# Earlier transposes on TensorE, and reordered residual, gain and output-add work on VectorE, in the per-group pipeline

A Trainium2 kernel in raw Bass, reviewed for correctness before it was run.

## The reference

~~~python
import numpy as np
import jax
import jax.numpy as jnp
def _softmax(x, axis=-1):
    return jax.nn.softmax(x, axis=axis)
def _gelu(x):
    return jax.nn.gelu(x, approximate=True)
def _silu(x):
    return jax.nn.silu(x)
def _sigmoid(x):
    return jax.nn.sigmoid(x)
def _layernorm(x, axis=-1, eps=1e-5):
    m = jnp.mean(x, axis=axis, keepdims=True)
    v = jnp.var(x, axis=axis, keepdims=True)
    return (x - m) / jnp.sqrt(v + eps)
def _scatter_add(tgt, idx, src, axis=0):
    return tgt.at[idx].add(src)
def _segment_sum(src, seg, n):
    return jax.ops.segment_sum(src, seg, n)
kernel_name = 'mk_conv_preact_d1_conv_nchw512_f99206'
def setup_inputs(seed: int = 0):
    np.random.seed(seed)
    _w = jnp.asarray
    def _rec_inputs():
        import jax
        import jax.numpy as jnp
        _gk = jax.random.key(seed)
        x = -8.268e-05 + 0.9999 * jax.random.normal(jax.random.fold_in(_gk, 1), (32, 512, 56, 56), jnp.float32)
        return x
    x = _rec_inputs()
    def _L0_conv_setup():
        import jax, jax.numpy as jnp
        import numpy as np
        N, C, H, W = (32, 512, 56, 56)
        M = 4
        CM = C // M
        K1 = 5
        K2 = 3
        P2 = 512 // 2
        def _dw_conv(f, kern, dil, pad):
            n, cm, h, w = f.shape
            fr = f.reshape(1, n * cm, h, w)
            kr = kern.reshape(n * cm, 1, kern.shape[-2], kern.shape[-1])
            o = jax.lax.conv_general_dilated(fr, kr, window_strides=(1, 1), padding=[(pad, pad), (pad, pad)], rhs_dilation=(dil, dil), feature_group_count=n * cm, dimension_numbers=('NCHW', 'OIHW', 'NCHW'))
            return o.reshape(n, cm, h, w)
        key = jax.random.key(seed)
        ks = jax.random.split(key, 13)
        s = lambda i, shape: jax.random.normal(ks[i], shape, jnp.float32) * 0.05
        return dict(x=jax.random.normal(ks[0], (N, C, H, W), jnp.float32), W_conv=s(1, (CM, C)), b_conv=s(2, (CM,)), wk=s(3, (K1 * K1,)), bk=s(4, (K1 * K1,)), wck=s(5, ()), bck=s(6, ()), wk2=s(7, (K2 * K2,)), bk2=s(8, (K2 * K2,)), wck2=s(9, ()), bck2=s(10, ()), W_fuse=s(11, (P2, CM)), b_fuse=s(12, (P2,)))
    _L0_conv_all = _L0_conv_setup()
    _L0_conv_in = {k: v for k, v in _L0_conv_all.items() if k in ('W_conv', 'b_conv', 'wk', 'bk', 'wck', 'bck', 'wk2', 'bk2', 'wck2', 'bck2', 'W_fuse', 'b_fuse', )}
    del _L0_conv_all
    return {
        "x": x,
        "L0_conv_W_conv": _L0_conv_in["W_conv"],
        "L0_conv_b_conv": _L0_conv_in["b_conv"],
        "L0_conv_wk": _L0_conv_in["wk"],
        "L0_conv_bk": _L0_conv_in["bk"],
        "L0_conv_wck": _L0_conv_in["wck"],
        "L0_conv_bck": _L0_conv_in["bck"],
        "L0_conv_wk2": _L0_conv_in["wk2"],
        "L0_conv_bk2": _L0_conv_in["bk2"],
        "L0_conv_wck2": _L0_conv_in["wck2"],
        "L0_conv_bck2": _L0_conv_in["bck2"],
        "L0_conv_W_fuse": _L0_conv_in["W_fuse"],
        "L0_conv_b_fuse": _L0_conv_in["b_fuse"],
    }
def reference(x, L0_conv_W_conv, L0_conv_b_conv, L0_conv_wk, L0_conv_bk, L0_conv_wck, L0_conv_bck, L0_conv_wk2, L0_conv_bk2, L0_conv_wck2, L0_conv_bck2, L0_conv_W_fuse, L0_conv_b_fuse):
    import jax
    import jax.numpy as jnp
    def _L0_conv_ref(x, W_conv, b_conv, wk, bk, wck, bck, wk2, bk2, wck2, bck2, W_fuse, b_fuse):
        import jax, jax.numpy as jnp
        import numpy as np
        N, C, H, W = (32, 512, 56, 56)
        M = 4
        CM = C // M
        K1 = 5
        K2 = 3
        P2 = 512 // 2
        def _dw_conv(f, kern, dil, pad):
            n, cm, h, w = f.shape
            fr = f.reshape(1, n * cm, h, w)
            kr = kern.reshape(n * cm, 1, kern.shape[-2], kern.shape[-1])
            o = jax.lax.conv_general_dilated(fr, kr, window_strides=(1, 1), padding=[(pad, pad), (pad, pad)], rhs_dilation=(dil, dil), feature_group_count=n * cm, dimension_numbers=('NCHW', 'OIHW', 'NCHW'))
            return o.reshape(n, cm, h, w)
        f = jax.nn.relu(jnp.einsum('nchw,oc->nohw', x, W_conv) + b_conv[None, :, None, None])
        g = jax.nn.relu(x.mean((2, 3)) @ W_conv.T + b_conv)
        kern1 = ((g[:, :, None] * wk + bk) * wck + bck).reshape(N, CM, K1, K1)
        kern2 = ((g[:, :, None] * wk2 + bk2) * wck2 + bck2).reshape(N, CM, K2, K2)
        o1 = _dw_conv(f, kern1, dil=1, pad=(K1 - 1) // 2)
        o2 = _dw_conv(f, kern2, dil=2, pad=2)
        y1 = jnp.einsum('nchw,oc->nohw', o1, W_fuse) + b_fuse[None, :, None, None]
        y2 = jnp.einsum('nchw,oc->nohw', o2, W_fuse) + b_fuse[None, :, None, None]
        return jnp.concatenate([y1, y2], axis=1)
    def _gn(v, G=32, eps=1e-5):
        B_, C_, H_, W_ = v.shape
        g = v.reshape(B_, G, C_ // G, H_, W_)
        m = jnp.mean(g, axis=(2, 3, 4), keepdims=True)
        s = jnp.var(g, axis=(2, 3, 4), keepdims=True)
        return ((g - m) / jnp.sqrt(s + eps)).reshape(v.shape)
    def _ln_c(v, eps=1e-6):
        m = jnp.mean(v, axis=1, keepdims=True)
        s = jnp.var(v, axis=1, keepdims=True)
        return (v - m) / jnp.sqrt(s + eps)
    def _ln_t(v, eps=1e-5):
        m = jnp.mean(v, axis=-1, keepdims=True)
        s = jnp.var(v, axis=-1, keepdims=True)
        return (v - m) / jnp.sqrt(s + eps)
    def _to_tokens(v):
        B_, C_, H_, W_ = v.shape
        return v.reshape(B_, C_, H_ * W_).transpose(0, 2, 1)
    def _from_tokens(t, like):
        B_, C_, H_, W_ = like.shape
        return t.transpose(0, 2, 1).reshape(B_, C_, H_, W_)
    x = x + _L0_conv_ref(_gn(x), L0_conv_W_conv, L0_conv_b_conv, L0_conv_wk, L0_conv_bk, L0_conv_wck, L0_conv_bck, L0_conv_wk2, L0_conv_bk2, L0_conv_wck2, L0_conv_bck2, L0_conv_W_fuse, L0_conv_b_fuse)
    return x
_drawn_inputs = setup_inputs
def setup_inputs(seed=0):
    import zlib
    import numpy as np
    out = dict(_drawn_inputs(seed))
    spreads = {}
    factors = {'L0_conv_b_conv': 3.98,
     'L0_conv_wk': 64.0,
     'L0_conv_bk': 39.633,
     'L0_conv_wk2': 200.0,
     'L0_conv_bk2': 200.0}
    for name, (base, spread) in spreads.items():
        noise = np.random.default_rng([zlib.crc32(name.encode()), seed]).standard_normal(out[name].shape)
        drawn = base * np.exp(spread * noise) if base else spread * noise
        out[name] = jnp.asarray(drawn.astype(out[name].dtype))
    for name, factor in factors.items():
        out[name] = (out[name] * factor).astype(out[name].dtype)
    return out
~~~

## The kernel before

This version passed the check below.

~~~python
from contextlib import ExitStack
import concourse.bass as bass
from concourse import mybir
ALU = mybir.AluOpType
ACT = mybir.ActivationFunctionType
AX = mybir.AxisListType
F32 = mybir.dt.float32
F32R = mybir.dt.float32r
F16 = mybir.dt.float16
U32 = mybir.dt.uint32
P = 128
N, C, H, W = 32, 512, 56, 56
CM = 128
CT = C // P
CPG = 16
EPS = 1e-5
K1, K2 = 5, 3
HALO = 2
HW = H * W
GROUP_ROWS = 8
GROUPS = H // GROUP_ROWS
CHUNK = GROUP_ROWS * W
BAND_ROWS = GROUP_ROWS // 2
BAND = BAND_ROWS * W
TILE_ROWS, TILE_COLS = 4, 28
TILE = TILE_ROWS * TILE_COLS
ROW_BLOCKS = GROUP_ROWS // TILE_ROWS
COL_BLOCKS = W // TILE_COLS
TILES = ROW_BLOCKS * COL_BLOCKS
WIN_ROWS = TILE_ROWS + 2 * HALO
WIN_COLS = TILE_COLS + 2 * HALO
WIN = WIN_ROWS * WIN_COLS
RING = 2 * GROUPS
AHEAD = RING - 1
CHUNKS = N * GROUPS
Y_BANK = (0, 1, 2, 0)
Y_BANK_BAND = (1, 2)
Y_START = 1
BN = 6
Y_STEP = CT
Y_EDGE = CT // 2
Y_IMAGE = Y_STEP * (GROUPS - 1) + 2 * Y_EDGE
O_IMAGE = 2 * GROUPS
VAR_AT, PAIR_AT, GAIN_AT = 2 * CT, 16, P
NORM_STEPS = 10
ODD, EVEN, TAIL = range(3)
SPLIT = 2.0 ** 11
TOP = 2.0 ** 14
XN_MAX = (CPG * HW) ** 0.5
XN_MEAN_MAX = CPG ** 0.5
TINY = 2.0 ** -60
def window(q):
    left, right = TILE_COLS * q - HALO, TILE_COLS * (q + 1) + HALO
    lo, hi = max(left, 0), min(right, W)
    return lo, hi, lo - left, hi - left
def share(b, band_row):
    top = TILE_ROWS * b - HALO
    lo, hi = max(top, band_row), min(top + WIN_ROWS, band_row + BAND_ROWS)
    return lo - band_row, lo - top, hi - lo
def build(nc, x, w_conv, b_conv, wk, bk, wck, bck, wk2, bk2, wck2, bck2, w_fuse, b_fuse, out):
    x_chunks = x.rearrange("n (t p) h w -> n p t (h w)", p=P)
    out_chunks = out.rearrange("n (t p) h w -> n p t (h w)", p=P)
    with ExitStack() as ctx:
        def sb(name, shape, dt=F32):
            return ctx.enter_context(nc.sbuf_tensor(name, shape, dt))
        def bank(name):
            return ctx.enter_context(nc.psum_tensor(name, [P, 512], F32))
        def sem(name):
            return ctx.enter_context(nc.semaphore(name))
        x_ring = sb("x_ring", [P, CT, RING * CHUNK])
        x_hi = sb("x_hi", [P, CT, CHUNK], F32R)
        x_lo = sb("x_lo", [P, CT, CHUNK], F32R)
        f_row = sb("f_row", [P, COL_BLOCKS, ROW_BLOCKS * TILE])
        gft = sb("gft", [P, TILES * CM])
        gain_rows = sb("gain_rows", [P, CM])
        gain_diag = sb("gain_diag", [P, CM])
        scaled_shift = sb("scaled_shift", [P, WIN])
        ft_hi = sb("ft_hi", [P, 2, 2, TILES * CM], F16)
        ft_lo = sb("ft_lo", [P, 2, 2, TILES * CM], F16)
        o_hi = sb("o_hi", [P, 3, 2, BAND], F32R)
        o_lo = sb("o_lo", [P, 3, 2, BAND], F32R)
        band_hi = sb("band_hi", [P, 2, 2, WIN], F16)
        band_lo = sb("band_lo", [P, 2, 2, WIN], F16)
        band_hi_down = sb("band_hi_down", [P, 2, 2, WIN], F16)
        band_f32 = sb("band_f32", [P, 2, 2, WIN])
        shifts = sb("shifts", [P, WIN_ROWS + 2 * HALO, WIN_COLS + 2 * HALO])
        wconv_raw = sb("wconv_raw", [P, C])
        wfuse_raw = sb("wfuse_raw", [P, 2, CM])
        wconv_t = sb("wconv_t", [P, CT, CM])
        wn = sb("wn", [P, CT, CM])
        wn_hi = sb("wn_hi", [P, CT, CM], F32R)
        wn_lo = sb("wn_lo", [P, CT, CM], F32R)
        wfuse_t = sb("wfuse_t", [P, 2, P])
        wfuse_hi = sb("wfuse_hi", [P, 2, P], F32R)
        wfuse_lo = sb("wfuse_lo", [P, 2, P], F32R)
        ident = sb("ident", [P, P])
        group_avg = sb("group_avg", [P, P])
        ones = sb("ones", [P, P])
        T1, T2 = K1 * K1, K2 * K2
        KC = 2 * T1 + 2 * T2 + 4
        taps_row = sb("taps_row", [1, KC])
        taps = sb("taps", [P, KC])
        tap_coef = sb("tap_coef", [P, 2, T1 + T2])
        bconv = sb("bconv", [P, 1])
        bfuse = sb("bfuse", [P, 2])
        stats = sb("stats", [P, CT, GROUPS * BN])
        chan = sb("chan", [P, CT, 2])
        grp = sb("grp", [P, CT, 2])
        dev = sb("dev", [P, CT])
        dev2 = sb("dev2", [P, CT])
        var = sb("var", [P, CT])
        std = sb("std", [P, CT])
        rstd = sb("rstd", [P, CT])
        newton = sb("newton", [P, CT])
        rvec = sb("rvec", [P, CT])
        shift_pair = sb("shift_pair", [P, CT, 2])
        wsq = sb("wsq", [P, C])
        wnorm2 = sb("wnorm2", [P, C // CPG])
        wnorm = sb("wnorm", [P, C // CPG])
        wreach = sb("wreach", [P, 1])
        babs = sb("babs", [P, 1])
        bound = sb("bound", [P, 4])
        tap_abs = sb("tap_abs", [P, 2, T1 + T2])
        f_scale = sb("f_scale", [P, 1])
        tap_scale = sb("tap_scale", [P, 1])
        o_scale = sb("o_scale", [P, 1])
        bias_f = sb("bias_f", [P, 1])
        gain = sb("gain", [P, 1])
        odd_bank = bank("odd_bank")
        even_bank = bank("even_bank")
        f_bank = bank("f_bank")
        ft_bank = bank("ft_bank")
        y_bank = [bank("y_bank0"), bank("y_bank1"), bank("y_bank2")]
        small_bank = bank("small_bank")
        def band_view(b):
            return b[:, 0:2 * BAND].rearrange("p (k r w) -> p k r w", k=2, w=W)
        odd_v, even_v = band_view(odd_bank), band_view(even_bank)
        def band_columns(b):
            return b[:, 0:2 * BAND].rearrange("p (k n) -> p k n", k=2)
        first_loaded = [sem(f"first_loaded{k}") for k in range(GROUPS)]
        x_loaded = sem("x_loaded")
        y_stored = sem("y_stored")
        params_loaded = sem("params_loaded")
        masks_zeroed = sem("masks_zeroed")
        masks_ready = sem("masks_ready")
        setup_mm = sem("setup_mm")
        wconv_ready = sem("wconv_ready")
        wfuse_ready = sem("wfuse_ready")
        wnorm2_ready = sem("wnorm2_ready")
        wnorm_ready = sem("wnorm_ready")
        bands_ready = sem("bands_ready")
        dve_chain = sem("dve_chain")
        norm_step = sem("norm_step")
        stats_done = sem("stats_done")
        chan_ready = sem("chan_ready")
        grp_done = sem("grp_done")
        dev_ready = sem("dev_ready")
        var_ready = sem("var_ready")
        std_ready = sem("std_ready")
        pair_ready = sem("pair_ready")
        pair_done = sem("pair_done")
        wn_ready = sem("wn_ready")
        bias_ready = sem("bias_ready")
        gain_ready = sem("gain_ready")
        gain_done = sem("gain_done")
        gain_rows_ready = sem("gain_rows_ready")
        coef_ready = sem("coef_ready")
        bands2_step = sem("bands2_step")
        bands2_ready = sem("bands2_ready")
        xh_ready = sem("xh_ready")
        xl_ready = sem("xl_ready")
        f_done = sem("f_done")
        f_ready = sem("f_ready")
        t_done = sem("t_done")
        gft_ready = sem("gft_ready")
        fth_ready = sem("fth_ready")
        ftl_ready = sem("ftl_ready")
        odd_done = sem("odd_done")
        even_done = sem("even_done")
        oh_ready = sem("oh_ready")
        ol_ready = sem("ol_ready")
        y_done = sem("y_done")
        y_added = sem("y_added")
        block = ctx.enter_context(nc.Block())
        def slot(n):
            return (n % 2) * HW
        def group_no(n, j):
            return GROUPS * n + j
        def odd_split(n, j):
            return O_IMAGE * n + 2 * j + 2
        def even_split(n, j):
            return O_IMAGE * n + 2 * j + 1
        def y_no(n, j, t):
            return Y_IMAGE * n + Y_STEP * (j - 1) + Y_EDGE + t + 1
        def y_first(n, t):
            return Y_IMAGE * n + t + 1
        def loaded(n, j):
            return 16 * (group_no(n, j) - GROUPS + 1)
        @block.sync
        def _(sp):
            def load(n, j, signal):
                at = (GROUPS * n + j) * CHUNK
                sp.dma_start(x_ring[:, :, at:at + CHUNK],
                             x_chunks[n, :, :, j * CHUNK:(j + 1) * CHUNK]).then_inc(signal, 16)
            load(0, 0, first_loaded[0])
            sp.dma_start(wconv_raw[:, :], w_conv).then_inc(params_loaded, 16)
            sp.dma_start(wfuse_raw[:, :, :], w_fuse.rearrange("(h p) c -> p h c", p=P)).then_inc(params_loaded, 16)
            sp.dma_start(bconv[:, :], b_conv.rearrange("(p a) -> p a", a=1)).then_inc(params_loaded, 16)
            for h in range(2):
                sp.dma_start(bfuse[:, h:h + 1], b_fuse[h * P:(h + 1) * P].rearrange("(p a) -> p a", a=1))\
                    .then_inc(params_loaded, 16)
            at = 0
            for v, size in ((wk, T1), (bk, T1), (wk2, T2), (bk2, T2), (wck, 1), (bck, 1), (wck2, 1), (bck2, 1)):
                sp.dma_start(taps_row[:, at:at + size], v.rearrange("(a n) -> a n", a=1)).then_inc(params_loaded, 16)
                at += size
            for k in range(1, GROUPS):
                load(0, k, first_loaded[k])
            for k in range(GROUPS, AHEAD):
                load(1, k - GROUPS, x_loaded)
                sp.wait_ge(x_loaded, loaded(1, k - GROUPS))
            START = 16 * (AHEAD - GROUPS)
            sp.sem_inc(y_stored, START)
            def store(k, earlier=True):
                n, j = k // GROUPS, k % GROUPS
                if isinstance(k, int) and k == CHUNKS - 1:
                    sp.wait_ge(y_added, Y_START + Y_IMAGE * N)
                else:
                    sp.wait_ge(y_added, Y_START + y_no(n, j + 1, Y_STEP - 1))
                if earlier:
                    sp.wait_ge(y_stored, 16 * k + START)
                    sp.wait_ge(x_loaded, 16 * k + START if loads else START + 16 * (CHUNKS - AHEAD))
                sp.dma_start(out_chunks[n, :, :, bass.ds(j * CHUNK, CHUNK)],
                             x_ring[:, :, bass.ds((k % RING) * CHUNK, CHUNK)]).then_inc(y_stored, 16)
            def load_ahead(k):
                m = k + AHEAD
                sp.dma_start(x_ring[:, :, bass.ds((m % RING) * CHUNK, CHUNK)],
                             x_chunks[m // GROUPS, :, :, bass.ds(m % GROUPS * CHUNK, CHUNK)]).then_inc(x_loaded, 16)
            loads = True
            store(0, earlier=False)
            load_ahead(0)
            with sp.Fori(1, CHUNKS - AHEAD) as k:
                store(k)
                load_ahead(k)
            loads = False
            with sp.Fori(CHUNKS - AHEAD, CHUNKS - 1) as k:
                store(k)
            store(CHUNKS - 1)
            sp.wait_ge(y_stored, START + 16 * CHUNKS)
        @block.gpsimd
        def _(pool):
            pool.memset(ident[:, :], 0.0).then_inc(masks_zeroed, 1)
            pool.memset(shifts[:, :, :], 0.0).then_inc(masks_zeroed, 1)
            pool.memset(group_avg[:, :], 1.0 / CPG).then_inc(masks_zeroed, 1)
            pool.memset(ones[:, :], 1.0).then_inc(masks_ready, 1)
            pool.wait_ge(masks_zeroed, 3)
            pool.affine_select(out=ident[:, :], in_=ident[:, :], compare_op=ALU.not_equal, fill=1.0,
                               base=0, pattern=[[-1, P]], channel_multiplier=1).then_inc(masks_ready, 1)
            inner = shifts[0:TILE, 2 * HALO:2 * HALO + TILE_ROWS, 2 * HALO:2 * HALO + TILE_COLS]
            pool.affine_select(out=inner, in_=inner, compare_op=ALU.not_equal, fill=1.0, base=0,
                               pattern=[[TILE_COLS, TILE_ROWS], [1, TILE_COLS]],
                               channel_multiplier=-1).then_inc(masks_ready, 1)
            ga = group_avg[:, :].rearrange("p (g e) -> p g e", e=CPG)
            pool.affine_select(out=ga, in_=ga, compare_op=ALU.is_ge, fill=0.0, base=0,
                               pattern=[[-CPG, P // CPG], [0, CPG]], channel_multiplier=1).then_inc(masks_zeroed, 1)
            pool.wait_ge(masks_zeroed, 4)
            pool.affine_select(out=ga, in_=ga, compare_op=ALU.is_ge, fill=0.0, base=CPG - 1,
                               pattern=[[CPG, P // CPG], [0, CPG]], channel_multiplier=-1).then_inc(masks_ready, 1)
            def split_x(n, j, at):
                for t in range(CT):
                    pool.wait_ge(xh_ready, CT * group_no(n, j) + t + 1)
                    pool.tensor_tensor(x_lo[:, t, :], x_ring[:, t, bass.ds(at, CHUNK)],
                                       x_hi[:, t, :].bitcast(F32), ALU.subtract).then_inc(xl_ready, 1)
            def image(n, final):
                here, there = pool.snap(slot(n)), pool.snap(slot(n + 1))
                split_x(n, 2, here + 2 * CHUNK)
                with pool.Fori(0, 4) as jj:
                    split_x(n, jj + 3, here + (jj + 3) * CHUNK)
                if not final:
                    split_x(n + 1, 0, there)
                    split_x(n + 1, 1, there + CHUNK)
            split_x(0, 0, 0)
            pool.wait_ge(coef_ready, 1)
            steps = 0
            scaled = scaled_shift[0:TILE, :].rearrange("p (r c) -> p r c", c=WIN_COLS)
            for tap in range(T2):
                dr, dc = 2 * (tap // K2), 2 * (tap % K2)
                view = shifts[0:TILE, dr:dr + WIN_ROWS, dc:dc + WIN_COLS]
                for ab in range(2):
                    acc = band_f32[0:TILE, ab, 1, :].rearrange("p (r c) -> p r c", c=WIN_COLS)
                    coef = tap_coef[0:TILE, ab, T1 + tap:T1 + tap + 1]
                    pool.tensor_scalar(acc if tap == 0 else scaled, view, coef, None, ALU.mult)\
                        .then_inc(bands2_step, 1)
                    steps += 1
                    pool.wait_ge(bands2_step, steps)
                    if tap > 0:
                        ins = pool.tensor_tensor(acc, acc, scaled, ALU.add)
                        ins.then_inc(bands2_step, 1)
                        steps += 1
                        pool.wait_ge(bands2_step, steps)
            pool.memset(scaled_shift[:, 0:1], 0.0).then_inc(bands2_ready, 1)
            split_x(0, 1, CHUNK)
            with pool.Fori(0, N - 1) as n:
                image(n, False)
            image(N - 1, True)
        @block.scalar
        def _(act):
            def root(n):
                act.wait_ge(var_ready, n + 1)
                nc.scalar.activation(std[:, :], var[:, :], ACT.Sqrt).then_inc(std_ready, 1)
            def round_x(at):
                for t in range(CT):
                    nc.scalar.activation(x_hi[:, t, :], x_ring[:, t, bass.ds(at, CHUNK)],
                                         ACT.Copy).then_inc(xh_ready, 1)
            def make_f(g):
                act.wait_ge(f_done, g + 1)
                by_rows = f_bank[:, 0:CHUNK].rearrange("p (r q c) -> p r q c", q=COL_BLOCKS, c=TILE_COLS)
                by_tiles = f_row[:, :, :].rearrange("p q (r c) -> p r q c", c=TILE_COLS)
                nc.scalar.activation(by_tiles, by_rows, ACT.Relu,
                                     bias=bias_f[:, 0:1], scale=f_scale[:, 0:1]).then_inc(f_ready, 1)
            def round_ft(g, parity):
                act.wait_ge(t_done, g + 1)
                nc.scalar.activation(ft_hi[0:TILE, parity, 0, :], ft_bank[0:TILE, :],
                                     ACT.Copy, scale=1.0 / SPLIT).then_inc(fth_ready, 1)
                act.wait_ge(gft_ready, g + 1)
                nc.scalar.activation(ft_hi[0:TILE, parity, 1, :], gft[0:TILE, :],
                                     ACT.Copy, scale=1.0 / SPLIT).then_inc(fth_ready, 1)
            def round_band(b, to):
                nc.scalar.activation(o_hi[:, to, :, :], band_columns(b), ACT.Copy,
                                     scale=o_scale[:, 0:1]).then_inc(oh_ready, 1)
            def step(n, j, parity, here, there, first=False, last=False, norm=None, more=True):
                g = group_no(n, j)
                if not first:
                    act.wait_ge(odd_done, g)
                    round_band(odd_bank, ODD)
                act.wait_ge(even_done, g + 1)
                round_band(even_bank, EVEN)
                if last:
                    if more:
                        act.wait_ge(bias_ready, n + 2)
                        make_f(g + 1)
                    act.wait_ge(odd_done, g + 1)
                    round_band(odd_bank, TAIL)
                    if more:
                        act.wait_ge(x_loaded, loaded(n + 1, 1))
                        round_x(there + CHUNK)
                elif norm is None:
                    make_f(g + 1)
                    round_x(here + (j + 2) * CHUNK)
                else:
                    make_f(g + 1)
                    if norm:
                        act.wait_ge(x_loaded, loaded(n + 1, 0))
                        round_x(there)
                        root(n + 1)
                if more:
                    round_ft(g + 1, parity)
            def image(n, final):
                here, there = act.snap(slot(n)), act.snap(slot(n + 1))
                step(n, 0, 1, here, there, first=True)
                with act.Fori(0, 2) as jj:
                    step(n, 2 * jj + 1, 0, here, there)
                    step(n, 2 * jj + 2, 1, here, there)
                step(n, 5, 0, here, there, norm=not final)
                step(n, 6, 0, here, there, last=True, more=not final)
            act.wait_ge(wnorm2_ready, 1)
            nc.scalar.activation(wnorm[:, :], wnorm2[:, :], ACT.Sqrt).then_inc(wnorm_ready, 1)
            act.wait_ge(first_loaded[0], 16)
            round_x(0)
            root(0)
            act.wait_ge(bias_ready, 1)
            make_f(0)
            act.wait_ge(first_loaded[1], 16)
            round_x(CHUNK)
            round_ft(0, 0)
            with act.Fori(0, N - 1) as n:
                image(n, False)
            image(N - 1, True)
        @block.vector
        def _(dve):
            links = [0]
            def link(ins):
                links[0] += 1
                ins.then_inc(dve_chain, 1)
                dve.wait_ge(dve_chain, links[0])
            nc.vector.memset(newton[:, :], 0.0).then_inc(y_added, Y_START)
            dve.wait_ge(setup_mm, 1)
            link(nc.vector.tensor_copy(taps[:, :], small_bank[:, 0:KC]))
            s = 2 * T1 + 2 * T2
            for at, a0, b0, T, k in ((0, 0, T1, T1, s), (T1, 2 * T1, 2 * T1 + T2, T2, s + 2)):
                nc.vector.tensor_scalar(tap_coef[:, 1, at:at + T], taps[:, a0:a0 + T], taps[:, k:k + 1],
                                        None, ALU.mult)
                link(nc.vector.tensor_scalar(tap_coef[:, 0, at:at + T], taps[:, b0:b0 + T], taps[:, k:k + 1],
                                             taps[:, k + 1:k + 2], ALU.mult, ALU.add))
            link(nc.vector.tensor_tensor(wsq[:, :], wconv_raw[:, :], wconv_raw[:, :], ALU.mult))
            nc.vector.tensor_reduce(wnorm2[:, :], wsq[:, :].rearrange("p (g e) -> p g e", e=CPG),
                                    AX.X, ALU.add).then_inc(wnorm2_ready, 1)
            link(nc.vector.tensor_scalar(babs[:, :], bconv[:, :], -1.0, None, ALU.mult))
            link(nc.vector.tensor_tensor(babs[:, :], babs[:, :], bconv[:, :], ALU.max))
            dve.wait_ge(wnorm_ready, 1)
            link(nc.vector.tensor_reduce(wreach[:, :], wnorm[:, :], AX.X, ALU.add))
            link(nc.vector.tensor_scalar(bound[:, 0:1], wreach[:, :], XN_MEAN_MAX, babs[:, 0:1], ALU.mult, ALU.add))
            link(nc.vector.tensor_scalar(bound[:, 1:2], wreach[:, :], XN_MAX, babs[:, 0:1], ALU.mult, ALU.add))
            link(nc.vector.tensor_scalar(bound[:, 0:1], bound[:, 0:1], 1.0, None, ALU.max))
            link(nc.vector.tensor_scalar(bound[:, 2:3], bound[:, 1:2], bound[:, 0:1], TINY, ALU.mult, ALU.max))
            link(nc.vector.tensor_scalar(tap_abs[:, :, :], tap_coef[:, :, :], -1.0, None, ALU.mult))
            link(nc.vector.tensor_tensor(tap_abs[:, :, :], tap_abs[:, :, :], tap_coef[:, :, :], ALU.max))
            link(nc.vector.tensor_reduce(bound[:, 3:4], tap_abs[:, :, :].rearrange("p a t -> p (a t)"),
                                         AX.X, ALU.max))
            link(nc.vector.tensor_scalar(bound[:, 3:4], bound[:, 3:4], TINY, None, ALU.max))
            link(nc.vector.tensor_scalar(bound[:, 2:4].bitcast(U32), bound[:, 2:4].bitcast(U32), 0x7F800000,
                                         None, ALU.bitwise_and))
            link(nc.vector.reciprocal(bound[:, 0:2], bound[:, 2:4]))
            nc.vector.tensor_scalar(f_scale[:, :], bound[:, 0:1], TOP * SPLIT, None, ALU.mult)
            nc.vector.tensor_scalar(o_scale[:, :], bound[:, 2:3], 1.0 / TOP, bound[:, 3:4], ALU.mult, ALU.mult)
            link(nc.vector.tensor_scalar(tap_scale[:, :], bound[:, 1:2], TOP, None, ALU.mult))
            link(nc.vector.tensor_scalar(o_scale[:, :], o_scale[:, :], 1.0 / TOP, None, ALU.mult))
            nc.vector.tensor_scalar(tap_coef[:, :, :], tap_coef[:, :, :], tap_scale[:, 0:1], None,
                                    ALU.mult).then_inc(coef_ready, 1)
            dve.wait_ge(coef_ready, 1)
            dve.wait_ge(setup_mm, 2)
            nc.vector.tensor_copy(wconv_t[:, :, :],
                                  y_bank[0][:, :].rearrange("p (t o) -> p t o", t=CT)).then_inc(wconv_ready, 1)
            dve.wait_ge(setup_mm, 3)
            link(nc.vector.tensor_copy(wfuse_t[:, :, :], y_bank[1][:, 0:2 * P].rearrange("p (h o) -> p h o", h=2)))
            link(nc.vector.tensor_copy(wfuse_hi[:, :, :], wfuse_t[:, :, :]))
            nc.vector.tensor_tensor(wfuse_lo[:, :, :], wfuse_t[:, :, :], wfuse_hi[:, :, :].bitcast(F32),
                                    ALU.subtract).then_inc(wfuse_ready, 1)
            def channel_stats(at, k, tiles=range(CT)):
                for t in tiles:
                    ins = nc.vector.bn_stats(stats[:, t, bass.ds(BN * k, BN)], x_ring[:, t, bass.ds(at, CHUNK)])
                return ins
            def small(ins, n, k):
                ins.then_inc(norm_step, 1)
                dve.wait_ge(norm_step, NORM_STEPS * n + k)
            def norm_channels(n):
                dve.wait_ge(stats_done, 2 * n + 2)
                nc.vector.memset(newton[:, :], 0.0)
                for t in range(CT):
                    ins = nc.vector.bn_aggr(chan[:, t, :], stats[:, t, :])
                ins.then_inc(chan_ready, 1)
            def norm_deviations(n):
                dve.wait_ge(grp_done, 2 * n + 1)
                small(nc.vector.tensor_copy(grp[:, :, :], small_bank[:, 0:2 * CT].rearrange("p (t s) -> p t s", s=2)),
                      n, 1)
                small(nc.vector.tensor_tensor(dev[:, :], chan[:, :, 0], grp[:, :, 0], ALU.subtract), n, 2)
                nc.vector.tensor_tensor(dev2[:, :], dev[:, :], dev[:, :], ALU.mult).then_inc(dev_ready, 1)
            def norm_variance(n):
                dve.wait_ge(grp_done, 2 * n + 2)
                nc.vector.scalar_tensor_tensor(var[:, :], small_bank[:, VAR_AT:VAR_AT + CT], EPS, grp[:, :, 1],
                                               ALU.add, ALU.add).then_inc(var_ready, 1)
            def norm_factors(n):
                dve.wait_ge(std_ready, n + 1)
                small(nc.vector.reciprocal(rstd[:, :], std[:, :]), n, 3)
                small(nc.vector.tensor_tensor(newton[:, :], rstd[:, :], rstd[:, :], ALU.mult), n, 4)
                small(nc.vector.tensor_tensor(newton[:, :], newton[:, :], var[:, :], ALU.mult), n, 5)
                small(nc.vector.tensor_scalar(newton[:, :], newton[:, :], -0.5, 1.5, ALU.mult, ALU.add), n, 6)
                small(nc.vector.tensor_tensor(rvec[:, :], newton[:, :], rstd[:, :], ALU.mult), n, 7)
                nc.vector.scalar_tensor_tensor(shift_pair[:, :, 0], grp[:, :, 0], -1.0, rvec[:, :],
                                               ALU.mult, ALU.mult)
                nc.vector.tensor_tensor(shift_pair[:, :, 1], dev[:, :], rvec[:, :], ALU.mult).then_inc(pair_ready, 1)
            def norm_weights(n):
                for t in range(CT):
                    ins = nc.vector.tensor_scalar(wn[:, t, :], wconv_t[:, t, :], rvec[:, t:t + 1], None, ALU.mult)
                small(ins, n, 8)
                small(nc.vector.tensor_copy(wn_hi[:, :, :], wn[:, :, :]), n, 9)
                nc.vector.tensor_tensor(wn_lo[:, :, :], wn[:, :, :], wn_hi[:, :, :].bitcast(F32),
                                        ALU.subtract).then_inc(wn_ready, 1)
            def norm_biases(n):
                dve.wait_ge(pair_done, n + 1)
                nc.vector.tensor_scalar(bias_f[:, :], small_bank[:, PAIR_AT:PAIR_AT + 1], bconv[:, 0:1],
                                        f_scale[:, 0:1], ALU.add, ALU.mult).then_inc(bias_ready, 1)
                small(nc.vector.tensor_scalar(gain[:, :], small_bank[:, PAIR_AT + 1:PAIR_AT + 2], bconv[:, 0:1],
                                              0.0, ALU.add, ALU.max), n, 10)
                nc.vector.tensor_scalar(gain_diag[:, :], ident[:, :], gain[:, 0:1], None,
                                        ALU.mult).then_inc(gain_ready, 1)
            def norm_gain(n):
                dve.wait_ge(gain_done, n + 1)
                nc.vector.tensor_copy(gain_rows[:, :], small_bank[:, GAIN_AT:GAIN_AT + CM]).then_inc(gain_rows_ready, 1)
                dve.wait_ge(gain_rows_ready, n + 1)
            for j in range(GROUPS):
                dve.wait_ge(first_loaded[j], 16)
                ins = channel_stats(j * CHUNK, j)
            ins.then_inc(stats_done, 2)
            norm_channels(0)
            norm_deviations(0)
            norm_variance(0)
            norm_factors(0)
            norm_weights(0)
            norm_biases(0)
            norm_gain(0)
            for tap in range(T1):
                dr, dc = tap // K1, tap % K1
                view = shifts[0:TILE, dr:dr + WIN_ROWS, dc:dc + WIN_COLS]
                for ab in range(2):
                    acc = band_f32[0:TILE, ab, 0, :].rearrange("p (r c) -> p r c", c=WIN_COLS)
                    coef = tap_coef[0:TILE, ab, tap:tap + 1]
                    if tap == 0:
                        ins = nc.vector.tensor_scalar(acc, view, coef, None, ALU.mult)
                    else:
                        ins = nc.vector.scalar_tensor_tensor(acc, view, coef, acc, ALU.mult, ALU.add)
                link(ins)
            dve.wait_ge(bands2_ready, 1)
            link(nc.vector.tensor_copy(band_hi[0:TILE, :, :, :], band_f32[0:TILE, :, :, :]))
            nc.vector.tensor_scalar(band_hi_down[0:TILE, :, :, :], band_hi[0:TILE, :, :, :], 1.0 / SPLIT,
                                    None, ALU.mult)
            nc.vector.tensor_tensor(band_lo[0:TILE, :, :, :], band_f32[0:TILE, :, :, :],
                                    band_hi[0:TILE, :, :, :], ALU.subtract).then_inc(bands_ready, 1)
            def rest_of_band(b, to, value):
                dve.wait_ge(oh_ready, value)
                nc.vector.scalar_tensor_tensor(o_lo[:, to, :, :], band_columns(b), o_scale[:, 0:1],
                                               o_hi[:, to, :, :].bitcast(F32),
                                               ALU.mult, ALU.subtract).then_inc(ol_ready, 1)
            def rest_of_ft(g, parity):
                dve.wait_ge(fth_ready, 2 * g + 1)
                gains = gain_rows[0:TILE, :].rearrange("p (a c) -> p a c", a=1).broadcast_to([TILE, TILES, CM])
                nc.vector.scalar_tensor_tensor(ft_lo[0:TILE, parity, 0, :], ft_hi[0:TILE, parity, 0, :], -SPLIT,
                                               ft_bank[0:TILE, :], ALU.mult, ALU.add).then_inc(ftl_ready, 1)
                nc.vector.tensor_tensor(gft[0:TILE, :].rearrange("p (t c) -> p t c", c=CM),
                                        ft_bank[0:TILE, :].rearrange("p (t c) -> p t c", c=CM), gains,
                                        ALU.mult).then_inc(gft_ready, 1)
            def rest_of_gft(g, parity):
                dve.wait_ge(fth_ready, 2 * g + 2)
                nc.vector.scalar_tensor_tensor(ft_lo[0:TILE, parity, 1, :], ft_hi[0:TILE, parity, 1, :], -SPLIT,
                                               gft[0:TILE, :], ALU.mult, ALU.add).then_inc(ftl_ready, 1)
            def add_y(n, j, tiles, at):
                for t in tiles:
                    dve.wait_ge(y_done, y_no(n, j, t))
                    xs = x_ring[:, t, bass.ds(at, CHUNK)]
                    nc.vector.scalar_tensor_tensor(xs, y_bank[Y_BANK[t]][:, 0:CHUNK], bfuse[:, t % 2:t % 2 + 1],
                                                   xs, ALU.add, ALU.add).then_inc(y_added, 1)
            def add_y_band(done, at):
                for h in range(2):
                    dve.wait_ge(y_done, done[h])
                    xs = x_ring[:, h:h + 3:2, bass.ds(at, BAND)]
                    nc.vector.scalar_tensor_tensor(xs, band_columns(y_bank[Y_BANK_BAND[h]]), bfuse[:, h:h + 1],
                                                   xs, ALU.add, ALU.add).then_inc(y_added, 1)
            def next_stats(n, there, k, tiles=range(CT)):
                dve.wait_ge(x_loaded, loaded(n + 1, k))
                return channel_stats(there + k * CHUNK, k, tiles)
            def image(n, final):
                here, there = dve.snap(slot(n)), dve.snap(slot(n + 1))
                rest_of_band(even_bank, EVEN, even_split(n, 0))
                if not final:
                    next_stats(n, there, 0)
                rest_of_ft(group_no(n, 1), 1)
                rest_of_gft(group_no(n, 1), 1)
                add_y_band((y_first(n, 0), y_first(n, 1)), here)
                with dve.Fori(0, 2) as jj:
                    for odd in (1, 0):
                        j = 2 * jj + (1 if odd else 2)
                        at = here + j * CHUNK - BAND
                        rest_of_band(odd_bank, ODD, odd_split(n, j - 1))
                        rest_of_band(even_bank, EVEN, even_split(n, j))
                        if not final:
                            next_stats(n, there, 3 * jj + (1 if odd else 3))
                        add_y(n, j, (0, 1), at)
                        rest_of_ft(group_no(n, j) + 1, 1 - odd)
                        rest_of_gft(group_no(n, j) + 1, 1 - odd)
                        add_y(n, j, (2, 3), at)
                        if not final:
                            ins = next_stats(n, there, 3 * jj + 2, (0, 1) if odd else (2, 3))
                            if not odd:
                                ins.then_inc(stats_done, 1)
                if not final:
                    norm_channels(n + 1)
                rest_of_band(odd_bank, ODD, odd_split(n, 4))
                rest_of_band(even_bank, EVEN, even_split(n, 5))
                if not final:
                    norm_deviations(n + 1)
                    norm_variance(n + 1)
                add_y(n, 5, (0, 1), here + 5 * CHUNK - BAND)
                if not final:
                    norm_factors(n + 1)
                rest_of_ft(group_no(n, 6), 0)
                rest_of_gft(group_no(n, 6), 0)
                if not final:
                    norm_weights(n + 1)
                add_y(n, 5, (2, 3), here + 5 * CHUNK - BAND)
                rest_of_band(odd_bank, ODD, odd_split(n, 5))
                if not final:
                    norm_biases(n + 1)
                rest_of_band(even_bank, EVEN, even_split(n, 6))
                rest_of_band(odd_bank, TAIL, odd_split(n, 6))
                if not final:
                    norm_gain(n + 1)
                add_y(n, 6, range(CT), here + 6 * CHUNK - BAND)
                if not final:
                    rest_of_ft(group_no(n + 1, 0), 0)
                    rest_of_gft(group_no(n + 1, 0), 0)
                add_y_band((y_no(n, GROUPS, 0), y_no(n, GROUPS, 1)), here + HW - BAND)
            rest_of_ft(0, 0)
            rest_of_gft(0, 0)
            with dve.Fori(0, N - 1) as n:
                image(n, False)
            image(N - 1, True)
        @block.tensor
        def _(pe):
            def three(dst, w, m, start, stop):
                nc.tensor.matmul(dst, w[0], m[0], start=start, stop=False)
                nc.tensor.matmul(dst, w[0], m[1], start=False, stop=False)
                return nc.tensor.matmul(dst, w[1], m[0], start=False, stop=stop)
            pe.wait_ge(params_loaded, 16 * 13)
            pe.wait_ge(masks_ready, 4)
            nc.tensor.matmul(small_bank[:, 0:KC], ones[0:1, :], taps_row[:, :], start=True, stop=True)\
                .then_inc(setup_mm, 1)
            for t in range(CT):
                ins = nc.tensor.transpose(y_bank[0][:, t * CM:(t + 1) * CM], wconv_raw[:, t * P:(t + 1) * P],
                                          ident[:, :])
            ins.then_inc(setup_mm, 1)
            for h in range(2):
                ins = nc.tensor.transpose(y_bank[1][:, h * P:(h + 1) * P], wfuse_raw[:, h, :], ident[:, :])
            ins.then_inc(setup_mm, 1)
            def average_channels(n):
                pe.wait_ge(chan_ready, n + 1)
                nc.tensor.matmul(small_bank[:, 0:2 * CT], group_avg[:, :], chan[:, :, :],
                                 start=True, stop=True).then_inc(grp_done, 1)
            def average_deviations(n):
                pe.wait_ge(dev_ready, n + 1)
                nc.tensor.matmul(small_bank[:, VAR_AT:VAR_AT + CT], group_avg[:, :], dev2[:, :],
                                 start=True, stop=True).then_inc(grp_done, 1)
            def conv_of_pair(n):
                pe.wait_ge(pair_ready, n + 1)
                for t in range(CT):
                    ins = nc.tensor.matmul(small_bank[:, PAIR_AT:PAIR_AT + 2], wconv_t[:, t, :], shift_pair[:, t, :],
                                           start=t == 0, stop=t == CT - 1)
                ins.then_inc(pair_done, 1)
            def spread_gain(n):
                pe.wait_ge(gain_ready, n + 1)
                nc.tensor.matmul(small_bank[:, GAIN_AT:GAIN_AT + CM], ones[:, :], gain_diag[:, :],
                                 start=True, stop=True).then_inc(gain_done, 1)
            def conv_in(g):
                if not isinstance(g, int) or g > 0:
                    pe.wait_ge(f_ready, g)
                for t in range(CT):
                    pe.wait_ge(xl_ready, CT * g + t + 1)
                    ins = three(f_bank[:, 0:CHUNK], (wn_hi[:, t, :], wn_lo[:, t, :]),
                                (x_hi[:, t, :], x_lo[:, t, :]), t == 0, t == CT - 1)
                ins.then_inc(f_done, 1)
            def transposes(g):
                pe.wait_ge(f_ready, g + 1)
                for q in range(COL_BLOCKS):
                    for b in range(ROW_BLOCKS):
                        t = ROW_BLOCKS * q + b
                        ins = nc.tensor.transpose(ft_bank[0:TILE, t * CM:(t + 1) * CM],
                                                  f_row[:, q, b * TILE:(b + 1) * TILE], ident[:, :])
                ins.then_inc(t_done, 1)
            def bands(view, band_row, parity, factors=(0, 1), fresh=False):
                pieces = [(a, q, b) for a in factors for q in range(COL_BLOCKS) for b in range(ROW_BLOCKS)
                          if share(b, band_row)[2] > 0]
                for a, q, b in pieces:
                    to_row, win_row, rows = share(b, band_row)
                    lo, hi, c0, c1 = window(q)
                    t = ROW_BLOCKS * q + b
                    dst = view[:, :, to_row:to_row + rows, lo:hi]
                    fh, fl = [v[0:TILE, parity, a, t * CM:(t + 1) * CM] for v in (ft_hi, ft_lo)]
                    bh, bl, bh_down = [v[0:TILE, a, :, :].rearrange("p k (r c) -> p k r c", c=WIN_COLS)
                                       [:, :, win_row:win_row + rows, c0:c1] for v in (band_hi, band_lo, band_hi_down)]
                    first, last = fresh and (a, q, b) == pieces[0], (a, q, b) == pieces[-1]
                    nc.tensor.matmul(dst, fh, bh, start=first, stop=False, skip_group_check=True)
                    nc.tensor.matmul(dst, fh, bl, start=False, stop=False, skip_group_check=True)
                    ins = nc.tensor.matmul(dst, fl, bh_down, start=False, stop=last, skip_group_check=True)
                return ins
            def fuse(n, j, tiles):
                for t in tiles:
                    if t == 0:
                        pe.wait_ge(y_added, Y_START + y_no(n, j, 0) - 1)
                    elif t == 3:
                        pe.wait_ge(y_added, Y_START + y_no(n, j, 0))
                    h = t % 2
                    m = [o[:, ODD:EVEN + 1, t // 2, :] for o in (o_hi, o_lo)]
                    three(y_bank[Y_BANK[t]][:, 0:CHUNK], (wfuse_hi[:, h, :], wfuse_lo[:, h, :]), m,
                          True, True).then_inc(y_done, 1)
            def fuse_band(free, slot):
                for h in range(2):
                    pe.wait_ge(y_added, free[h])
                    m = [o[:, slot, :, :] for o in (o_hi, o_lo)]
                    three(y_bank[Y_BANK_BAND[h]][:, 0:CHUNK], (wfuse_hi[:, h, :], wfuse_lo[:, h, :]), m,
                          True, True).then_inc(y_done, 1)
            def step(n, j, parity, first=False, last=False, norm=False, more=True):
                g = group_no(n, j)
                pe.wait_ge(ftl_ready, 2 * g + 1)
                if not first:
                    bands(odd_v, -BAND_ROWS, parity, (0,))
                bands(even_v, 0, parity, (0,), fresh=first)
                pe.wait_ge(ftl_ready, 2 * g + 2)
                if not first:
                    bands(odd_v, -BAND_ROWS, parity, (1,)).then_inc(odd_done, 1)
                bands(even_v, 0, parity, (1,)).then_inc(even_done, 1)
                if norm:
                    average_channels(n + 1)
                if more:
                    if last:
                        pe.wait_ge(wn_ready, n + 2)
                    conv_in(g + 1)
                if norm:
                    average_deviations(n + 1)
                if not first:
                    pe.wait_ge(ol_ready, odd_split(n, j - 1))
                ins = bands(odd_v, BAND_ROWS, parity, fresh=True)
                if last:
                    ins.then_inc(odd_done, 1)
                    if more:
                        spread_gain(n + 1)
                pe.wait_ge(ol_ready, even_split(n, j))
                if not first:
                    fuse(n, j, range(CT) if last else (0, 1))
                if more:
                    transposes(g + 1)
                if not last:
                    bands(even_v, 2 * BAND_ROWS, parity, fresh=True)
                if first:
                    fuse_band((Y_START + y_first(n, -1),) * 2, EVEN)
                elif last:
                    pe.wait_ge(ol_ready, odd_split(n, j))
                    fuse_band((Y_START + y_no(n, j, 1), Y_START + y_no(n, j, 2)), TAIL)
                else:
                    fuse(n, j, (2, 3))
                if norm:
                    conv_of_pair(n + 1)
            def image(n, final):
                step(n, 0, 0, first=True)
                with pe.Fori(0, 2) as jj:
                    step(n, 2 * jj + 1, 1)
                    step(n, 2 * jj + 2, 0)
                step(n, 5, 1, norm=not final)
                step(n, 6, 0, last=True, more=not final)
            average_channels(0)
            average_deviations(0)
            conv_of_pair(0)
            spread_gain(0)
            pe.wait_ge(wn_ready, 1)
            conv_in(0)
            transposes(0)
            pe.wait_ge(wfuse_ready, 1)
            pe.wait_ge(bands_ready, 1)
            with pe.Fori(0, N - 1) as n:
                image(n, False)
            image(N - 1, True)
_INS = ["x"] + ["L0_conv_" + k for k in
                ("W_conv", "b_conv", "wk", "bk", "wck", "bck", "wk2", "bk2", "wck2", "bck2", "W_fuse", "b_fuse")]
def kernel(**inputs):
    import numpy as _np
    import concourse.bacc as _bacc
    from concourse import mybir as _mybir
    from concourse.bass_utils import run_bass_kernel_spmd as _run
    nc = _bacc.Bacc("TRN2", target_bir_lowering=False, num_devices=1)
    arrays, args = {}, []
    for name in _INS:
        a = _np.ascontiguousarray(inputs[name])
        a = a.reshape(a.shape or (1,))
        arrays[f"in_{name}_dram"] = a
        args.append(nc.dram_tensor(f"in_{name}_dram", a.shape, _mybir.dt.from_np(a.dtype), kind="ExternalInput").ap())
    shape = tuple(inputs["x"].shape)
    args.append(nc.dram_tensor("out_0_dram", shape, _mybir.dt.float32, kind="ExternalOutput").ap())
    build(nc, *args)
    r = _run(nc, [arrays], core_ids=[0])
    return r.results[0]["out_0_dram"]
~~~

## The change

The change shortens the chain from one row group's transposes to the next group's banded matmuls. TensorE transposes the next group's features before it waits for the split of the even band and runs the fuse matmuls. VectorE forms the gain-scaled copy `gft` first and runs `rest_of_ft` ahead of the first two output adds. ScalarE can then round `gft` while VectorE computes `ft_lo` and adds outputs. The arithmetic is meant to stay the same.

~~~diff
--- before.py
+++ after.py
@@ -512,13 +512,13 @@
                                                ALU.mult, ALU.subtract).then_inc(ol_ready, 1)
             def rest_of_ft(g, parity):
                 dve.wait_ge(fth_ready, 2 * g + 1)
                 gains = gain_rows[0:TILE, :].rearrange("p (a c) -> p a c", a=1).broadcast_to([TILE, TILES, CM])
-                nc.vector.scalar_tensor_tensor(ft_lo[0:TILE, parity, 0, :], ft_hi[0:TILE, parity, 0, :], -SPLIT,
-                                               ft_bank[0:TILE, :], ALU.mult, ALU.add).then_inc(ftl_ready, 1)
                 nc.vector.tensor_tensor(gft[0:TILE, :].rearrange("p (t c) -> p t c", c=CM),
                                         ft_bank[0:TILE, :].rearrange("p (t c) -> p t c", c=CM), gains,
                                         ALU.mult).then_inc(gft_ready, 1)
+                nc.vector.scalar_tensor_tensor(ft_lo[0:TILE, parity, 0, :], ft_hi[0:TILE, parity, 0, :], -SPLIT,
+                                               ft_bank[0:TILE, :], ALU.mult, ALU.add).then_inc(ftl_ready, 1)
             def rest_of_gft(g, parity):
                 dve.wait_ge(fth_ready, 2 * g + 2)
                 nc.vector.scalar_tensor_tensor(ft_lo[0:TILE, parity, 1, :], ft_hi[0:TILE, parity, 1, :], -SPLIT,
                                                gft[0:TILE, :], ALU.mult, ALU.add).then_inc(ftl_ready, 1)
@@ -552,10 +552,10 @@
                         rest_of_band(odd_bank, ODD, odd_split(n, j - 1))
                         rest_of_band(even_bank, EVEN, even_split(n, j))
                         if not final:
                             next_stats(n, there, 3 * jj + (1 if odd else 3))
+                        rest_of_ft(group_no(n, j) + 1, 1 - odd)
                         add_y(n, j, (0, 1), at)
-                        rest_of_ft(group_no(n, j) + 1, 1 - odd)
                         rest_of_gft(group_no(n, j) + 1, 1 - odd)
                         add_y(n, j, (2, 3), at)
                         if not final:
                             ins = next_stats(n, there, 3 * jj + 2, (0, 1) if odd else (2, 3))
@@ -567,12 +567,12 @@
                 rest_of_band(even_bank, EVEN, even_split(n, 5))
                 if not final:
                     norm_deviations(n + 1)
                     norm_variance(n + 1)
+                rest_of_ft(group_no(n, 6), 0)
                 add_y(n, 5, (0, 1), here + 5 * CHUNK - BAND)
                 if not final:
                     norm_factors(n + 1)
-                rest_of_ft(group_no(n, 6), 0)
                 rest_of_gft(group_no(n, 6), 0)
                 if not final:
                     norm_weights(n + 1)
                 add_y(n, 5, (2, 3), here + 5 * CHUNK - BAND)
@@ -700,13 +700,13 @@
                 if last:
                     ins.then_inc(odd_done, 1)
                     if more:
                         spread_gain(n + 1)
+                if more:
+                    transposes(g + 1)
                 pe.wait_ge(ol_ready, even_split(n, j))
                 if not first:
                     fuse(n, j, range(CT) if last else (0, 1))
-                if more:
-                    transposes(g + 1)
                 if not last:
                     bands(even_v, 2 * BAND_ROWS, parity, fresh=True)
                 if first:
                     fuse_band((Y_START + y_first(n, -1),) * 2, EVEN)
~~~

## The check

The check is the build for the chip, then a run in the instruction-level simulator with its race detector on. The run must end, and the outputs must be finite and agree with the reference within bounds. The ways it can end:

A. it passes
B. a data race: two accesses to the same memory (SBUF, PSUM or DRAM) that nothing orders, a PSUM bank conflict among them
C. a semaphore race: a wait that different increments can meet, or an increment or clear that is not ordered with a wait and can change what the wait sees
D. deadlock or hang: instructions wait on each other for ever, whether the build finds the cycle, the simulator stops, or the run times out
E. NaN or inf turns up in an output or on the way
F. wrong values: finite, but they differ from the reference by more than the check allows
G. a read of memory that was never written or still holds another tile's data, or an access out of bounds
H. the build refuses the kernel: no space, an operand or instruction that the hardware rules do not allow, or a check of the builder such as low-precision accumulation
I. the chip stops the program with an error

## The review, before the run

Only program order on TensorE and VectorE changes. The questions are whether an ordering that other code relied on is lost, and whether a new wait cycle appears.

**`ft_bank` (highest risk).** `transposes(g+1)` overwrites it. Group g's readers are ScalarE's first `round_ft` activation and VectorE's `gft` and `ft_lo`.
- TensorE has already passed `pe.wait_ge(ftl_ready, 2 * g + 2)` in the same step.
- That second increment comes from `rest_of_gft`, behind `fth_ready` 2g+2, which ScalarE gives only after `gft_ready` g+1.
- `ft_lo` precedes it in VectorE order and gives increment 2g+1.
- All three reads are therefore over. The `ol_ready` wait that the transposes jumped never guarded this bank.
- ScalarE and VectorE do not collide on it. VectorE starts after `fth_ready` 2g+1, and ScalarE's next action reads `gft` in SBUF.

**`gft`.** The new write for g+1 follows `fth_ready` 2g+3. That needs t_done g+2, which TensorE gives after `ftl_ready` 2g+2. Both readers of the old `gft` are finished by then.

**`ft_hi` / `ft_lo`.** ScalarE may now write `ft_hi[parity,1]` while VectorE reads `ft_hi[parity,0]`, but the ranges are disjoint. TensorE already read factor 0 while ScalarE wrote factor 1.
- Inside an image, `bands(even_v, 2 * BAND_ROWS, parity)` reads the other parity from the one being filled.
- Step 6 and the next image's step 0 both use parity 0. In step 6 the last reader is `bands(odd_v, BAND_ROWS, ...)`, which still precedes the transposes, and the even lower band is skipped. This is the place that deserves the least trust, and it holds.

**`even_bank`, `odd_bank`, `o_hi`, `o_lo`.** The wait `ol_ready, even_split(n, j)` still precedes both `fuse` and the fresh write of `even_v`. ScalarE's next rounds wait for `odd_done`/`even_done` of the following step, which TensorE issues after the fuses.

**`f_row`, `bias_f`, `wn_hi`.**
- `make_f(g+2)` waits for `conv_in(g+2)`, which follows the transposes in TensorE order.
- `norm_biases` still follows `conv_of_pair`, which comes after the `f_ready` wait.
- `norm_weights` is still behind `fth_ready` and `y_done` of step 5, so `conv_in` of group 6 has finished with the old weights.

**Deadlock, interior step.** VectorE now waits for `fth_ready` 2(g+1)+1 before `add_y(n, j, (0, 1))`. That needs t_done g+2, then f_ready g+2, then `conv_in(g+1)`. None of these needs an add from step j. Fuse t=0 waits only for earlier adds, and t=3 waits for add 0, which VectorE reaches once ScalarE has finished its first rounding.

**Deadlock, step 5.** ScalarE runs `root(n + 1)` before `round_ft`, so it needs `var_ready`. VectorE runs `norm_variance` before the moved `rest_of_ft`, and TensorE runs `average_deviations` before the transposes. There is no cycle. `norm_factors` finds `std_ready` already on its way.

**Deadlock, step 6.** The transposes wait for `make_f`, which waits for `bias_ready` n+2. `norm_biases` needs `pair_done` from step 5 and `odd_split(n, 5)`, both available before. VectorE's `rest_of_ft(n+1, 0)` stays after `add_y(n, 6, ...)`, and TensorE's fuses do not depend on it. The final image skips the transposes through `more=False`.

**Semaphores.** Per group: `t_done` +1, `gft_ready` +1, `fth_ready` +2, `ftl_ready` +2, all unchanged, each from one engine. The first `ftl_ready` increment still means `ft_lo[.., 0]`. The order of `y_added` increments is unchanged, so the store counts hold.

**Same-engine hazards.** `gft` to `rest_of_gft` is ordered through ScalarE by `gft_ready` and `fth_ready`. The newly adjacent VectorE operations share no written data. `gain_rows` is rewritten only in `norm_gain`, after the image's last moved read.

**Build and numerics.** Operands, dtypes, banks and start flags are the same, so values should match the earlier version.

Chances: A 94%, B 2%, C 1%, D 2%, E 0%, F 0.5%, G 0%, H 0.5%, I 0%.

Forecast: A

## The result

The version passed the check.

## An earlier try

An earlier version of this change failed with a data race:

~~~text
PsumBankConflict: PSUM bank conflict (core 0): DVE READ(ft_bank) and the earlier Activation READ(ft_bank) both use PSUM bank 3, partitions 0-31, and nothing orders them: the earlier instruction is Activation instruction #12 and engine DVE is only synchronized with Activation instructions through #7. Two engines may not access one 2048-byte PSUM bank within the same 32-partition quadrant at the same time, reads included and whether or not their bytes overlap (here partitions 0-111 on Activation and 0-111 on DVE): the bank is one single-ported RAM per partition and the hardware does not arbitrate. On trn2 the NEFF runs to completion and NRT reports TRAINIUM_NC_ERROR_TYPE_PSUM_COLLISION (NRT_EXEC_COMPLETED_WITH_ERR, code 1004), a colliding read can return corrupted data and a colliding Activation or DVE write is mostly dropped; measured for every pairing of a PE write, an Activation read or write and a DVE read or write in one block, clean across quadrants and across banks. Order the two with a semaphore wait, or put them on different banks. (neuron-cc's scheduler fences such pairs, in a pass concourse does not run; Tile serializes the accesses to each PSUM bank.)
[cut]
~~~

From that version to this one:

~~~diff
--- before.py
+++ after.py
@@ -511,12 +511,11 @@
                                                o_hi[:, to, :, :].bitcast(F32),
                                                ALU.mult, ALU.subtract).then_inc(ol_ready, 1)
             def rest_of_ft(g, parity):
-                dve.wait_ge(t_done, g + 1)
+                dve.wait_ge(fth_ready, 2 * g + 1)
                 gains = gain_rows[0:TILE, :].rearrange("p (a c) -> p a c", a=1).broadcast_to([TILE, TILES, CM])
                 nc.vector.tensor_tensor(gft[0:TILE, :].rearrange("p (t c) -> p t c", c=CM),
                                         ft_bank[0:TILE, :].rearrange("p (t c) -> p t c", c=CM), gains,
                                         ALU.mult).then_inc(gft_ready, 1)
-                dve.wait_ge(fth_ready, 2 * g + 1)
                 nc.vector.scalar_tensor_tensor(ft_lo[0:TILE, parity, 0, :], ft_hi[0:TILE, parity, 0, :], -SPLIT,
                                                ft_bank[0:TILE, :], ALU.mult, ALU.add).then_inc(ftl_ready, 1)
             def rest_of_gft(g, parity):
~~~

## Which parts matter

Each of these was run through the same check:

- the change without its part at lines 516 to 517 (from `nc.vector.scalar_tensor_tensor(ft_lo[0:TILE, parity, 0, :], ft_hi[0:TI`) of the kernel before: failed with a data race ("RaceCondition: Single-core race (core 0) / WRITE(ft_lo) without proper synchronization with prior op WRITE(ft_lo) which is DVE instruction #138, but this WRITE is only synchronized with DVE instructions through #135. / Prior Instruction I-1209 : DVE TensorScalarPtr wait:S[fth_ready]>=1 out=[dt.float16@ft_lo_set:[[2048, 112], [1, 512]]] in=[dt.float16@ft_hi_set:[[2048, 112], [1, 512]], -2048, dt.float32@ft_bank_set:[[512, 112], [1, 512]]] op0=AluOpType.mult reverse0=False op1=AluOpType.add reverse1=False apply_transpose=False is_tensor_scalar_addr=False i")
- the change without its part at lines 521 to 521 (from `def rest_of_gft(g, parity):`) of the kernel before: read memory that it had not written, or went out of bounds ("RuntimeError: Attempt to read data for sbuf tensor ft_lo (id: 15) accessed memory that's uninitialized")
- the change without its part at lines 556 to 557 (from `add_y(n, j, (0, 1), at)`) of the kernel before: passed the check

## Why

The arithmetic, operands and semaphore totals are unchanged, so the outcome depends on ordering alone. The version passed the check.

**`ft_bank` between ScalarE and VectorE.** This is where the earlier try failed. There `rest_of_ft` began with `dve.wait_ge(t_done, g + 1)`, the same event that `round_ft` waits for, so both engines could read the bank together. The tool named that pair: "DVE READ(ft_bank) and the earlier Activation READ(ft_bank)". Two reads are enough; the Trainium skill, "PSUM — Partial Sum Buffer", counts reads against reads as collisions.

This version opens with `dve.wait_ge(fth_ready, 2 * g + 1)`, so ScalarE's read is over before either VectorE read starts. ScalarE's next activation waits for `gft_ready` and reads `gft`, not the bank. It can therefore run beside `ft_lo`.

**`ft_bank` against the earlier transposes.** Before `transposes(g+1)`, TensorE has passed `pe.wait_ge(ftl_ready, 2 * g + 2)`.
- Increment 2g+1 is `ft_lo`, which covers that read.
- Increment 2g+2 is `rest_of_gft`. It waited for `fth_ready` 2g+2, which ScalarE gives only after `gft_ready` g+1, so the `gft` read is covered.

The `ol_ready` wait that the transposes now precede guards `even_bank` and the `o` buffers. It still stands before `fuse` and the fresh write of `even_v`.

**`ft_hi`, `ft_lo`, `gft` reuse.** Each new write follows `t_done` of the new group, so it follows TensorE's waits on the old one. Parity repeats only from step 6 to the next image's step 0. There the last reader, `bands(odd_v, BAND_ROWS, parity, fresh=True)`, still precedes the transposes. ScalarE's `act.wait_ge(odd_done, g + 1)` in that step, which these matmuls answer, also stands before its `round_ft`, so the reuse has a second cover.

**Wait cycles.**
- Interior steps: VectorE now holds adds 0 and 1 behind `rest_of_ft`. In TensorE order the transposes precede `fuse`, and they need only `f_ready`, which needs no add of that step.
- Step 5: ScalarE calls `root(n + 1)` before `round_ft`. VectorE calls `norm_variance` before the moved `rest_of_ft`. With those two VectorE calls swapped, VectorE would wait for `fth_ready` while ScalarE waited for `var_ready`, a hang (not run).
- Step 6: `rest_of_ft(group_no(n + 1, 0), 0)` stays after `add_y(n, 6, range(CT), ...)`. Fuse t=3 waits for add 0 of that step, and VectorE gives it without waiting for the next transposes. Hoisting that call while TensorE kept its old order would have closed a cycle (not run).

**The runs with a part left out.** Omitting the deletion leaves `ft_lo` written twice. The detector reported the second write as unordered with the first, on one engine. Omitting the insertion leaves factor 0 of `ft_lo` unwritten, and the run read uninitialized memory. The two parts are halves of one move; neither run tests the old instruction order, which the kernel before used and passed with.

Omitting the interior-step move of `rest_of_ft` still passed, so that move is not needed for correctness.

**Not settled.** No run left out the step 5 move or the transposes move alone. No run shows whether the change saves time.

## On a chip

The pass says nothing of speed: nothing shown measures whether the reordering shortens the run. It rests on the simulator's model for the `ft_bank` ordering; the Trainium skill's "PSUM — Partial Sum Buffer" says a collision on trn2 gives an error status and wrong reads, and here the code's `fth_ready` wait is what keeps the two engines' reads of one group apart.

## The review in hindsight

The forecast was right. The deciding step was "ScalarE and VectorE do not collide on it. VectorE starts after `fth_ready` 2g+1": the earlier try failed at exactly that wait when it named `t_done` instead.

The review gave "least trust" to the parity repeat at the image boundary; the failed try points to the shared reads of `ft_bank` as the more delicate place, though the review did list that bank first.

One argument is thin. For `gain_rows` it says only that the rewrite comes "after the image's last moved read". Program order on VectorE is not enough, as the run with `ft_lo` written twice shows. The code does close it: `rest_of_gft` waits for `fth_ready` 2g+2, which ScalarE gives only after `gft_ready`, so the read has finished before `norm_gain` writes.

## What to carry to other kernels

When a consumer of a PSUM bank is moved earlier, check every other engine that reads or writes the same bank, because two unordered reads by different engines in one bank and quadrant are already a conflict; waiting for the producer does not order a reader against another engine's reader that waits for the same event. For a wait that an instruction is moved across, list which buffers that wait guards, and find the wait that still covers the moved one. On VectorE, close same-engine reuse by a semaphore chain or an explicit drain and not by program order: the detector reported two writes of one buffer by that engine.
